# A change to a kernel

A Trainium2 kernel in raw Bass. Each change is traced through the code before it is run; then its result is given, and at the end why.

## The inputs

The reference program's inputs, by name, type and shape:

~~~text
x: float32 [3125, 256]
src: int32 [53125]
dst: int32 [53125]
edge_weight: float32 [53125]
L0_gnn_weight_l: float32 [256, 256]
L0_gnn_bias_l: float32 [256]
L0_gnn_weight_r: float32 [256, 256]
L0_gnn_bias_r: float32 [256]
L0_ffn_gate_w: float32 [256, 8]
L0_ffn_gate_b: float32 [8]
L0_ffn_w1: float32 [8, 256, 1024]
L0_ffn_b1: float32 [8, 1024]
L0_ffn_w2: float32 [8, 1024, 256]
L0_ffn_b2: float32 [8, 256]
~~~

## The kernel

This version passes the check below. Parts that the changes do not touch are left out, as marked.

~~~python
import concourse.bass as bass
from concourse import mybir
from contextlib import ExitStack
P = 128
N_NODES, D, F_HID, N_EXP = 3125, 256, 1024, 8
N_EDGES = 53125
KD = D // P
KF = F_HID // P
NB = -(-N_NODES // P)
LAST = N_NODES - (NB - 1) * P
EP = 125
EC = N_EDGES // EP
SC = 5
CC = EC // SC
UN = 5
NG = NB // UN
PIECE = CC // NG
HALVES = ((0, (PIECE + 1) // 2), ((PIECE + 1) // 2, PIECE))
CAP = 512
NJ = CAP // P
SHORT = -(-NJ * LAST // P)
SHIFT = (NJ - SHORT) * P
REC = 6
ROUNDS = -(-(EP * CC + SHIFT) // CAP)
LW = NB * REC
SLOTS = 489
# ... lines 27 to 39 stand in the diff
    ACT = mybir.ActivationFunctionType
    AX = mybir.AxisListType
    ctx = ExitStack()
    def sb(name, shape, dt):
        return ctx.enter_context(nc.sbuf_tensor(name, shape, dt))
# ... lines 45 to 52 left out
    def sem(name):
        return ctx.enter_context(nc.semaphore(name))
    with ctx:
        ident = sb("ident", [P, P], f32)
        before = sb("before", [EP, EP], bf16)
        upto = sb("upto", [P, P], bf16)
        ones = sb("ones", [P, P], bf16)
# ... lines 60 to 63 left out
        iota_i = sb("iota_i", [P, CAP], i32)
        iota_rank = sb("iota_rank", [P, CAP], f16)
        rev = sb("rev", [P, N_EXP], f32)
# ... lines 67 to 74 stand in the diff
        gb = sb("gb", [1, N_EXP], f32)
        b1_rows = sb("b1_rows", [N_EXP * KF, P], f32)
        b1_cols = sb("b1_cols", [P, N_EXP * KF], f32)
        b2_all = sb("b2_all", [P, N_EXP, D], f32)
# ... lines 79 to 86 left out
        acc = nodes[:, :].rearrange("p (n d) -> p n d", d=D)
        z_sb = nodes[:, 2 * KF * D:2 * KF * D + NT * D].rearrange("p (t d) -> p t d", d=D)
        early = region("early", 2 * NB * D)
        parts = {}
        def place(name, at, words, dt=f32):
            parts[name] = (at, at + words)
            assert at + words <= 2 * NB * D
            return early[:, at:at + words] if dt == f32 else placed(name, "early", at, words, dt)
# ... lines 95 to 101 stand in the diff
        odd = place("odd", parts["xnT"][1], 6 * D).bitcast(i32).rearrange("p (i t d) -> p i t d", i=3, t=2)
        stats = sb("stats", [P, UN, 6], f32)
        moments = sb("moments", [P, NB, 2], f32)
        rstd = sb("rstd", [P, NB, 1], f32)
        moments2 = sb("moments2", [P, UN, 2], f32)
        rstd2 = sb("rstd2", [P, UN, 1], f32)
        xn = sb("xn", [P, UN, D], f32)
        xt = sb("xt", [P, UN, D], f32)
        xr = xn
# ... lines 111 to 117 stand in the diff
        rank_top = sb("rank_top", [EP, 1], f32)
        rank_new = sb("rank_new", [1, 1], f32)
        rank_run = sb("rank_run", [1, 1], f32)
        rank_max = sb("rank_max", [1, 1], i32)
# ... lines 122 to 132 left out
        t_dst = sb("t_dst", [P, (SC + 1) * NB * NJ], u32)
        tmp_dst = sb("tmp_dst", [P, NJ, NB], f32)
        t_src = sb("t_src", [P, (SC + 1) * NB * NJ], f32)
# ... lines 136 to 150 stand in the diff
            return ps_sort[:, i, :] if i < 4 else bank[i - 4][:, :]
        HL = (4, 5, 6, 4, 5)
        AG = (4, 5, 6, 4, 5)
        TP = (0, 1, 2, 3, 0)
# ... lines 155 to 170 stand in the diff
        R = {n: sem("more_" + n) for n in ("rank_ready row_ready sort_used sort_done table_ready idx_ready hot_ready "
# ... lines 172 to 180 stand in the diff
            eng.sem_inc(S["passed"], 1)
        def record_rows(eng, s, g, c0, c1):
# ... lines 183 to 188 left out
        def more_rounds(eng, free, body):
            eng.wait_ge(S["max_ready"], SC)
            largest = eng.value_load(rank_max[0:1, 0:1], min_val=0, max_val=EP * CC + SHIFT)
            with eng.If(largest > CAP):
                eng.wait_ge(S["calm"], 1)
                for name, n in free:
                    eng.sem_inc(R[name], n)
# ... lines 196 to 204 left out
        def _(sp):
# ... lines 206 to 210 left out
            for rows, edge in ((e_src, src), (e_dst, dst), (e_w, edge_weight)):
                sp.dma_start(rows[:, :], edge.rearrange("(p c) -> p c", c=EC)).then_inc(S["edges_in"], 16)
            for g in range(1, NG):
                load_x(g)
            sp.wait_ge(S["consts2"], 1)
            sp.dma_start(acc[0:LAST, NB - 1, :], x[(NB - 1) * P:N_NODES, :]).then_inc(s_x[NG - 1], 16)
            for k in range(KD):
                sp.dma_start(wlr[:, k, D:2 * D], weight_r[k * P:(k + 1) * P, :]).then_inc(S["more_in"], 16)
            sp.dma_start(bias[:, 0, :], bias_l[None, :]).then_inc(S["more_in"], 16)
            sp.dma_start(bias[:, 1, :], bias_r[None, :]).then_inc(S["more_in"], 16)
            sp.dma_start(gw[:, :, :], gate_w.rearrange("(k p) e -> p k e", p=P)).then_inc(S["more_in"], 16)
            sp.dma_start(gb[:, :], gate_b[None, :]).then_inc(S["more_in"], 16)
            sp.dma_start(b1_rows[:, :], b1.rearrange("e (f p) -> (e f) p", p=P)).then_inc(S["more_in"], 16)
            with sp.Fori(0, NG) as g:
                sp.wait_ge(S["h_evac"], g * UN + 2 * UN)
                sp.dma_start(h_rows[bass.ds(g * (UN * P), UN * P), :].rearrange("(n p) d -> p n d", p=P),
                             h_sb[:, bass.ds(g * UN, UN), :]).then_inc(S["h_stored"], 16)
# ... lines 228 to 236 stand in the diff
            def load_w1(e):
                sp.dma_start(w1_raw.rearrange("p (k f) -> p k f", k=KD),
                             w1[bass.ds(e, 1)].rearrange("a (k p) f -> p (a k) f", p=P)).then_inc(S["w1_in"], 16)
            def load_w2(e):
                sp.dma_start(w2_raw.rearrange("p (f d) -> p f d", f=KF),
# ... lines 242 to 273 stand in the diff
            pool.memset(ident[:, :], 0.0)
            pool.memset(before[:, :], 1.0)
            pool.memset(upto[:, :], 1.0)
            pool.iota(iota_block[:, :], pattern=[[1, NB]], base=0, channel_multiplier=0,
                      allow_small_or_imprecise_dtypes=True)
            pool.iota(iota_node[:, :], pattern=[[1, P]], base=0, channel_multiplier=0,
                      allow_small_or_imprecise_dtypes=True)
# ... lines 281 to 286 stand in the diff
            pool.memset(ones_row[:, :], 1.0)
            pool.memset(run[:, :], 1.0)
            pool.memset(fills[:, 0, :], 0.0)
# ... lines 290 to 294 left out
            pool.affine_select(out=ident[:, :], in_=ident[:, :], compare_op=ALU.not_equal, fill=1.0,
                               base=0, pattern=[[-1, P]], channel_multiplier=1)
            pool.affine_select(out=before[:, :], in_=before[:, :], compare_op=ALU.is_gt, fill=0.0,
# ... lines 298 to 305 stand in the diff
            pool.tensor_copy(rec[:, :, 3], e_w[:, :])
            pool.drain()
            pool.tensor_tensor(w_rest, e_w[:, :], rec[:, :, 3], ALU.subtract)
# ... lines 309 to 313 left out
            def rows(g):
# ... lines 315 to 322 left out
            def gathers(Q, n, us=range(UN), short=False):
                for u in us:
                    after(pool, Q["idx_ready"], n * UN + (u + 1))
                    for j in range(SHORT if short and u == UN - 1 else NJ):
# ... lines 327 to 342 stand in the diff
                    gathers(S, g + s * NG)
                gathers(S, s * NG + (NG - 1), short=True)
            def more(s, k):
# ... lines 346 to 365 stand in the diff
                                   w1_parts[:, 0, :, :].rearrange("p k f -> p (k f)").bitcast(f32), ALU.subtract
                                   ).then_inc(S["w1_split"], 1)
            def split_w2(e, s):
                after(pool, S["w2_hi"], e + 1)
# ... lines 370 to 396 stand in the diff
                for s in range(2):
                    expert(2 * q + (1 + s), 1 - s)
# ... lines 399 to 404 stand in the diff
                act.dma_start(wlr[:, k, 0:D], weight_l[k * P:(k + 1) * P, :]).then_inc(S["w_in"], 16)
            act.sem_inc(S["xt_ready"], UN)
            act.sem_inc(S["h_evac"], UN)
# ... lines 408 to 411 left out
            for g in range(NG):
                for t in range(g * UN, (g + 1) * UN):
                    act.wait_ge(S["tp_ready"], UN + t + 1)
                    act.activation(xT[:, t, :], b(TP[t % UN])[:, 0:D], ACT.Copy).then_inc(S["xt_ready"], 1)
# ... lines 416 to 449 left out
            act.wait_ge(S["table_ready"], SC)
            for u in range(UN):
                copy_idx(S, (SC - 1) * NG, (SC - 1) * NG, u)
            def exponent(g):
                act.wait_ge(S["lmax_ready"], g + 1)
                act.activation(sm[:, 1, :, :], sm[:, 0, :, :], ACT.Exp).then_inc(S["exp_ready"], 1)
            def turned(g, u):
                act.wait_ge(S["tp2_ready"], g * UN + (u + 1))
# ... lines 458 to 478 stand in the diff
                act.wait_ge(S["hl_ready"], 8 * e + KF)
                act.activation(w1_parts[:, 0, :, :].rearrange("p k f -> p (k f)"), w1_raw, ACT.Copy
                               ).then_inc(S["w1_hi"], 1)
            def round_w2(e, s, again=True):
                act.wait_ge(S["w2_in"], 16 * e + 16)
                if again:
                    act.wait_ge(S["y_ready"], 2 * e - 2)
                act.activation(w2_parts[s][:, 0, :, :].rearrange("p f d -> p (f d)"), w2_raw, ACT.Copy
                               ).then_inc(S["w2_hi"], 1)
# ... lines 488 to 493 stand in the diff
                    act.wait_ge(S["tpe_ready"], 2 * e + (2 * KD + k + 1))
                    act.activation(xnT[:, 0, k, :], b(k), ACT.Copy).then_inc(S["xn_hi"], 1)
            def hidden(e):
                for f in range(KF):
                    act.wait_ge(S["hl_ready"], 8 * e + (KF + f + 1))
                    act.wait_ge(S["hid_split"], 8 * e + (f + 1))
                    bias_f = b1_cols[:, bass.ds(8 * e + f, 1)]
                    act.activation(hid[:, 0, f, 0:EVEN], b(UP[f])[:, 0:EVEN], ACT.Relu, bias=bias_f)
# ... lines 502 to 507 stand in the diff
                round_w2(e + 1, 1 - s, again)
            rows_hi(0)
            expert(0, 0, again=False)
# ... lines 511 to 515 left out
        def _(pe):
            pe.sem_inc(S["agg_done"], UN)
            pe.sem_inc(S["tp_ready"], UN)
            pe.sem_inc(S["hp_ready"], UN)
            pe.sem_inc(S["hl_ready"], KF)
            pe.sem_inc(S["tpe_ready"], 2 * KD)
            pe.sem_inc(S["sort_used"], 2)
            pe.sem_inc(S["lg_ready"], UN)
            pe.wait_ge(S["const"], 1)
            pe.wait_ge(S["w_in"], 16 * KD)
            def project(g):
                for u in range(UN):
# ... lines 528 to 530 left out
                    for k in range(KD):
                        last = pe.transpose(b(TP[u])[:, k * P:(k + 1) * P], xn[:, u, k * P:(k + 1) * P], ident[:, :])
                    last.then_inc(S["tp_ready"], 1)
                for u in range(UN):
# ... lines 535 to 537 left out
                    for k in range(KD):
                        last = pe.matmul(b(HL[u])[:, 0:D], lhsT=xT[:, t, k * P:(k + 1) * P],
                                         rhs=wlr[:, k, 0:D], start=(k == 0), stop=(k == KD - 1))
                    last.then_inc(S["hp_ready"], 1)
            def base(s):
# ... lines 543 to 549 left out
            def close_sort(Q):
                for j in range(NJ):
                    last = pe.matmul(ps_sort[:, j, 0:LW], lhsT=zero_bf[0:EP, 0:P], rhs=zero_bf[0:EP, 0:LW],
                                     start=False, stop=True)
                last.then_inc(Q["sort_done"], 1)
            def sort_piece(Q, m):
                for i, (c0, c1) in enumerate(HALVES):
                    pe.wait_ge(Q["row_ready"], 2 * m + (i + 1))
                    for c in range(c0, c1):
                        pe.wait_ge(Q["rank_ready"], m * PIECE + (c + 1))
                        for j in range(NJ):
                            last = pe.matmul(ps_sort[:, j, 0:LW], lhsT=at_rank[:, c, j * P:(j + 1) * P],
                                             rhs=at_blk[:, c, :], start=False, stop=False)
                    last.then_inc(Q["sort_used"], 1)
            def aggregate(Q, n, us=range(UN), own=False, at=None, short=False):
                for u in us:
# ... lines 566 to 581 left out
                    for j in range(tiles):
                        last = pe.matmul(b(AG[u])[:, 0:D], lhsT=hot[:, u * NJ + j, :],
# ... lines 584 to 629 left out
            def turn(g, d, u):
                pe.wait_ge(S["x2_ready"], g * UN + (u + 1))
# ... lines 632 to 638 stand in the diff
                for k in range(KD):
                    pe.matmul(LG[d][:, u, :], lhsT=xt[:, u, k * P:(k + 1) * P], rhs=gw[:, k, :],
# ... lines 641 to 660 stand in the diff
                        logits(g, d, u - 2)
# ... lines 662 to 684 stand in the diff
                pe.wait_ge(S["w1_split"], e + 1)
                pe.wait_ge(S["xn_split"], 2 * e + 4)
                for f in range(KF):
                    pe.wait_ge(S["relu_done"], 8 * e + used(UP, f))
                    for k in range(KD):
                        last = split_product(b(UP[f])[:, 0:EVEN], lambda i: w1_parts[:, i, k, f * P:(f + 1) * P],
                                             lambda i: xnT[:, i, k, 0:EVEN], k == 0, k == KD - 1)
                    last.then_inc(S["hl_ready"], 1)
            def down(e, s, h):
                pe.wait_ge(S["w2_split"], e + 1)
                pe.wait_ge(S["y_read"], 2 * e + (h + 1))
                for i in range(2):
                    t = 2 * h + i
                    for f in range(KF):
                        if t == 0:
                            pe.wait_ge(S["hid_split"], 8 * e + (f + 3))
                        last = split_product(b(DOWN[h])[:, i * D:(i + 1) * D],
# ... lines 702 to 704 left out
            def expert(e, s):
                up(e)
                turn_rows(e + 1, 1 - s)
                for h in range(2):
                    down(e, s, h)
# ... lines 710 to 718 left out
        def _(dve):
            dve.sem_inc(S["acc_added"], UN)
            dve.sem_inc(S["xt2_ready"], UN)
            dve.sem_inc(S["xn_split"], 2)
# ... lines 723 to 731 stand in the diff
            countT = count[:, :].rearrange("p (b c) -> p b c", c=CC)
            def block_hot(s):
                dve.tensor_tensor(blkT, blk[:, None, bass.ds(s * CC, CC)].broadcast_to([EP, NB, CC]),
# ... lines 735 to 836 left out
            for i, (data, op, by) in enumerate(((e_src, ALU.logical_shift_right, 7), (e_src, ALU.bitwise_and, 127),
                                                (e_dst, ALU.logical_shift_right, 4), (e_dst, ALU.bitwise_and, 15))):
                last = dve.tensor_scalar(e_bits[:, i, :], data[:, :], by, None, op)
            last.then_inc(S["bits_ready"], 1)
            normalize(0)
            spread(1)
# ... lines 843 to 848 stand in the diff
            block_hot(0)
            dve.sem_inc(S["block_ready"], 1)
# ... lines 851 to 882 left out
            def more(s, k):
# ... lines 884 to 899 left out
                dve.sem_inc(R["swept"], 1)
            more_rounds(dve, (("acc_added", UN),), more)
            dve.sem_inc(S["tail_ready"], 1)
            def smv(i):
                return sm[:, i, :, :]
# ... lines 905 to 918 stand in the diff
                dve.tensor_reduce(MAXL, LG[d], AX.X, ALU.max)
                dve.drain()
                dve.tensor_tensor(smv(0), LG[d], wide(MAXL), ALU.subtract).then_inc(S["lmax_ready"], 1)
# ... lines 922 to 932 stand in the diff
                dve.tensor_tensor(smv(3), smv(3), rev5, ALU.mult)
                dve.drain()
                dve.tensor_reduce(TOP, smv(3), AX.X, ALU.max)
# ... lines 936 to 1051 stand in the diff
_INS = ['x', 'src', 'dst', 'edge_weight', 'L0_gnn_weight_l', 'L0_gnn_bias_l', 'L0_gnn_weight_r', 'L0_gnn_bias_r',
        'L0_ffn_gate_w', 'L0_ffn_gate_b', 'L0_ffn_w1', 'L0_ffn_b1', 'L0_ffn_w2', 'L0_ffn_b2']
def kernel(**inputs):
# ... lines 1055 to 1059 left out
    arrays, args = {}, []
    for name in _INS:
        a = _np.ascontiguousarray(inputs[name])
# ... lines 1063 to 1070 stand in the diff
~~~

## The check

Each version is built for the chip and then run in the instruction-level simulator with its race detector on. The run must end, and the outputs must be finite and agree with the reference within bounds. A version can fail by a data race, a semaphore race, a deadlock, NaN or inf, wrong values, a read of memory that it has not written, or a refusal by the build. The simulator fills memory that was never written with NaN and refuses most reads of bytes that still belong to an earlier tile. The race detector takes semaphore waits and drains, with what follows from them, as order. Queue order serves between TensorE's matmuls and transposes, except in the row-tile case below; on another engine it does not order a compute instruction's write after an earlier compute instruction's read, whatever the distance. It also counts as data races, when nothing orders them, two engines on one PSUM bank and 32-partition quadrant, reads included; two matmuls from different row tiles of one tiling mode into one bank and quadrant; and two Pool instructions in which different Q7 cores both read or both write the same 16 partitions, the cores being counted from each operand's start partition. A wait on an engine's compute instruction covers its earlier compute instructions. Most reads of SBUF or PSUM bytes last written under another tensor's name are refused, padding included.

## Change 1, to the kernel above

~~~diff
--- before.py
+++ after.py
@@ -27,13 +27,14 @@
 EVEN = SLOTS + SLOTS % 2
 ROWS_E = 512
 NT = ROWS_E // P
-ROW = 2 * D + 2
+SEAT = 5
+SW = N_EXP * SEAT
 EPS = 1e-5
 FLT_MAX = 3.4028234663852886e38
 FAR = 65536.0
 assert EP * EC == N_EDGES and SC * CC == EC and NG * PIECE == CC and NG * UN == NB
 def graph_moe(nc, x, src, dst, edge_weight, weight_l, bias_l, weight_r, bias_r,
-              gate_w, gate_b, w1, b1, w2, b2, h_rows, dispatch, out):
+              gate_w, gate_b, w1, b1, w2, b2, h_rows, norm_rows, out):
     f32, f32r, bf16, f16 = mybir.dt.float32, mybir.dt.float32r, mybir.dt.bfloat16, mybir.dt.float16
     i32, u32 = mybir.dt.int32, mybir.dt.uint32
     ALU = mybir.AluOpType
@@ -67,8 +68,9 @@
         token1 = sb("token1", [P, NB], f32)
         valid = sb("valid", [P, NB], f32)
         fills = sb("fills", [P, 3, D], f32)
-        zero_row = sb("zero_row", [P, ROW], f32)
-        zero_bf = sb("zero_bf", [P, LW], bf16)
+        token_i = sb("token_i", [P, 3, NB], i32)
+        token_parts = sb("token_parts", [P, NB, 2], bf16)
+        zero_bf = sb("zero_bf", [P, max(LW, NT * SW)], bf16)
         wlr = sb("wlr", [P, KD, 2 * D], f32)
         bias = sb("bias", [1, 2, D], f32)
         gw = sb("gw", [P, KD, N_EXP], f32)
@@ -95,7 +97,9 @@
         xT = place("xT", 0, NB * D).rearrange("p (n d) -> p n d", d=D)
         h_sb = place("h", NB * D, NB * D).rearrange("p (n d) -> p n d", d=D)
         hot = place("hot", NB * D, UN * NJ * P).rearrange("p (n m) -> p n m", m=P)
-        drow = place("drow", 0, 2 * UN * ROW).rearrange("p (s u w) -> p s u w", s=2, w=ROW)
+        norm = place("norm", 0, 2 * UN * D).rearrange("p (s u d) -> p s u d", s=2, d=D)
+        at_place = place("at_place", parts["hot"][1], UN * ROWS_E // 2).bitcast(bf16).rearrange(
+            "p (u r) -> p u r", u=UN)
         full = place("full", 0, 2 * ROWS_E).rearrange("p (i t) -> p i t", i=2)
         hid = place("hid", parts["full"][1], 2 * KF * ROWS_E, f32r).rearrange("p (i f t) -> p i f t", i=2, f=KF)
         xnT = place("xnT", parts["hid"][1], 2 * KD * ROWS_E, f32r).rearrange("p (i k t) -> p i k t", i=2, k=KD)
@@ -111,7 +115,7 @@
         e_src = sb("e_src", [EP, EC], i32)
         e_dst = sb("e_dst", [EP, EC], i32)
         e_w = sb("e_w", [EP, EC], f32)
-        landed = sb("landed", [P, max(UN * NJ * D, 2 * NT * ROW)], f32)
+        landed = sb("landed", [P, UN * NJ * D], f32)
         fetched = landed[:, 0:UN * NJ * D].rearrange("p (n d) -> p n d", d=D)
         e_bits = landed[0:EP, 0:4 * EC].bitcast(i32).rearrange("p (i c) -> p i c", i=4)
         w_rest = landed[0:EP, 4 * EC:5 * EC]
@@ -136,15 +140,22 @@
         t_w = sb("t_w", [P, (SC + 1) * NB * NJ], f32)
         idx = sb("idx", [P, UN, NJ], u32)
         sm = sb("sm", [P, 8, UN, N_EXP], f32)
-        sc1 = sb("sc1", [P, 8, UN], f32)
+        sc1 = sb("sc1", [P, 5, UN], f32)
         hot_e = sb("hot_e", [P, UN, N_EXP], bf16)
         hot_sum = sb("hot_sum", [P, N_EXP], bf16)
         hot_new = sb("hot_new", [P, N_EXP], f32)
-        slot = sb("slot", [P, UN], u32)
-        xs_norm = landed[:, 0:2 * NT * D].rearrange("p (s t w) -> p s t w", s=2, t=NT)
-        xs = landed[:, 2 * NT * D:2 * NT * ROW].rearrange("p (s t w) -> p s t w", s=2, t=NT)
-        tok = sb("tok", [P, 2, NT], u32)
-        tok_f = sb("tok_f", [P, 2, NT], f32)
+        entry = sb("entry", [P, UN, SEAT], bf16)
+        entry_rest = sb("entry_rest", [P, UN], f32)
+        entries = sb("entries", [P, UN, SW], bf16)
+        seat_token = sb("seat_token", [P, N_EXP, NT], f32)
+        seat_tmp = sb("seat_tmp", [P, N_EXP, NT], f32)
+        seat_prob = sb("seat_prob", [P, N_EXP, NT], f32)
+        seat_from = sb("seat_from", [P, N_EXP, NT], u32)
+        seat_to = sb("seat_to", [P, N_EXP, NT], u32)
+        xs = landed[:, 0:2 * NT * D].rearrange("p (s t d) -> p s t d", s=2, t=NT)
+        row_from = sb("row_from", [P, 2, NT], u32)
+        row_to = sb("row_to", [P, 2, NT], u32)
+        prob = sb("prob", [P, 2, NT], f32)
         bank = [pb(f"bank{i}", [P, 512]) for i in range(4, 8)]
         ps_sort = pb("ps_sort", [P, 4, 512])
         def b(i):
@@ -155,16 +166,17 @@
         TP2 = (0, 1, 0, 1, 0)
         UP, DOWN = (2, 3, 6, 7, 2, 3, 6, 7), (4, 5)
         LG = [b(i)[:, 0:UN * N_EXP].rearrange("p (u e) -> p u e", e=N_EXP) for i in (2, 7)]
-        POS = b(3)[:, 0:UN * N_EXP].rearrange("p (u e) -> p u e", e=N_EXP)
+        POS = [b(i)[:, UN * N_EXP:2 * UN * N_EXP].rearrange("p (u e) -> p u e", e=N_EXP) for i in (2, 7)]
+        SEATS = b(3)[:, 0:NT * SW]
         def used(banks, u):
             n = len(banks)
             return next(v for v in range(n + u - 1, -1, -1) if banks[v % n] == banks[u]) + 1
         names = ("const passed consts2 edges_in w_in x_in bits_ready parts_ready wparts_ready total_ready base_ready "
                  "var_ready std_ready xn_ready tp_ready xt_ready hp_ready h_evac h_stored mom_ready calm block_ready row_ready xr_ready tail_ready "
                  "blk_ready rank_ready sort_used sort_done table_ready idx_ready hot_ready agg_done "
-                 "acc_added zeroed x2_ready x1_copied tp2_ready xt2_ready lg_ready lmax_ready exp_ready "
-                 "hote_ready pos_ready slot_ready drow_free dispatched x1_out "
-                 "xs_free tpe_ready xn_hi xn_split hl_ready relu_done hid_split y_ready y_read z_ready z_free w1_in w2_in w1_hi w2_hi w1_split w2_split more_in b2_in b1_t b1_ready "
+                 "acc_added x2_ready tp2_ready xt2_ready lg_ready lmax_ready exp_ready "
+                 "hote_ready pos_ready place_ready seat_done seats_ready from_ready row_from_ready x1_out "
+                 "tpe_ready xn_hi xn_split hl_ready relu_done hid_split y_ready y_read z_ready w1_in w2_in w1_hi w2_hi w1_split w2_split more_in b2_in b1_t b1_ready "
                  "top_ready top_t max_ready").split()
         S = {n: sem(n) for n in names}
         S["fetch"] = [sem(f"fetch{u}") for u in range(UN)]
@@ -172,9 +184,8 @@
                                            "agg_done acc_added swept").split()}
         R["fetch"] = [sem(f"more_fetch{u}") for u in range(UN)]
         s_x = [sem(f"x_in{g}") for g in range(NG)]
-        s_disp = [sem(f"disp{u}") for u in range(UN)]
-        s_norm = [sem(f"norm_in{i}") for i in range(2)]
         s_xs = [sem(f"xs_in{i}") for i in range(2)]
+        s_rows = [sem(f"rows_stored{i}") for i in range(2)]
         s_out = [sem(f"out_tile{t}") for t in range(NT)]
         def after(eng, semaphore, value):
             eng.wait_ge(semaphore, value)
@@ -228,9 +239,6 @@
             sp.dma_start(b2_all[:, :, :].rearrange("p e d -> p (e d)"),
                          b2.rearrange("e d -> (e d)")[None, :].broadcast_to([P, N_EXP * D])
                          ).then_inc(S["b2_in"], 16)
-            sp.wait_ge(S["zeroed"], 1)
-            sp.dma_start(dispatch.rearrange("(n p) w -> p n w", p=P),
-                         zero_row[:, None, :].broadcast_to([P, N_EXP * NT, ROW])).then_inc(S["dispatched"], 16)
             sp.wait_ge(S["table_ready"], SC)
             sp.wait_ge(S["max_ready"], SC)
             sp.wait_ge(S["tail_ready"], 1)
@@ -242,32 +250,19 @@
                              w2[bass.ds(e, 1)].rearrange("a (f p) d -> p (a f) d", p=P)).then_inc(S["w2_in"], 16)
             load_w1(0)
             load_w2(0)
+            for g in range(NG):
+                sp.wait_ge(S["x2_ready"], (g + 1) * UN)
+                sp.dma_start(norm_rows[g * UN * P:(g + 1) * UN * P, :].rearrange("(n p) d -> p n d", p=P),
+                             norm[:, g % 2, :, :]).then_inc(s_rows[g % 2], 16)
             sp.wait_ge(S["acc_added"], SC * NB + UN)
             sp.dma_start(out[0:(NB - 1) * P, :].rearrange("(n p) d -> p n d", p=P), acc[:, 0:NB - 1, :]
                          ).then_inc(S["x1_out"], 16)
             sp.dma_start(out[(NB - 1) * P:N_NODES, :], acc[0:LAST, NB - 1, :]).then_inc(S["x1_out"], 16)
-            def rows_of(e):
-                return dispatch[bass.ds(e * ROWS_E, ROWS_E), :].rearrange("(t p) w -> p t w", p=P)
-            def load_norm(e, s):
-                sp.wait_ge(S["tpe_ready"], 2 * e + 2)
-                sp.dma_start(xs_norm[:, s, :, :], rows_of(e)[:, :, 0:D]).then_inc(s_norm[s], 16)
-            def load_rest(e, s):
-                sp.wait_ge(S["xs_free"], e + 1)
-                sp.dma_start(xs[:, s, :, :], rows_of(e)[:, :, D:]).then_inc(s_xs[s], 16)
-            sp.wait_ge(S["drow_free"], NG + 2)
-            load_norm(0, 0)
-            load_rest(0, 0)
-            def following(e, s):
-                load_norm(e + 1, 1 - s)
+            with sp.Fori(0, N_EXP - 1) as e:
                 sp.wait_ge(S["w1_split"], e + 1)
                 load_w1(e + 1)
                 sp.wait_ge(S["w2_split"], e + 1)
                 load_w2(e + 1)
-                load_rest(e + 1, 1 - s)
-            following(0, 0)
-            with sp.Fori(0, (N_EXP - 2) // 2) as q:
-                for s in range(2):
-                    following(2 * q + (1 + s), 1 - s)
         @block.gpsimd
         def _(pool):
             pool.memset(acc[:, NB - 1, :], 0.0).then_inc(S["consts2"], 1)
@@ -281,6 +276,7 @@
             pool.iota(iota_i[:, :], pattern=[[1, CAP]], base=1, channel_multiplier=0)
             pool.iota(rev[:, :], pattern=[[-1, N_EXP]], base=N_EXP, channel_multiplier=0,
                       allow_small_or_imprecise_dtypes=True)
+            pool.iota(token_i[:, 0, :], pattern=[[P, NB]], base=1, channel_multiplier=1)
             pool.iota(token1[:, :], pattern=[[P, NB]], base=1, channel_multiplier=1,
                       allow_small_or_imprecise_dtypes=True)
             pool.memset(ones[:, :], 1.0)
@@ -298,8 +294,6 @@
                                base=0, pattern=[[1, EP]], channel_multiplier=-1)
             pool.affine_select(out=upto[:, :], in_=upto[:, :], compare_op=ALU.is_ge, fill=0.0,
                                base=0, pattern=[[1, P]], channel_multiplier=-1)
-            pool.drain()
-            pool.memset(zero_row[:, :], 0.0).then_inc(S["zeroed"], 1)
             pool.drain()
             pool.sem_inc(S["const"], 1)
             pool.wait_ge(S["edges_in"], 48)
@@ -327,16 +321,6 @@
                         pool.indirect_dma_start(
                             fetched[:, u * NJ + j, :], None, h_rows,
                             bass.IndirectOffsetOnAxis(ap=idx[:, u, j:j + 1], axis=0)).then_inc(Q["fetch"][u], 16)
-            def scatters(g, d):
-                for u in range(UN):
-                    after(pool, S["slot_ready"], g + 1)
-                    pool.indirect_dma_start(
-                        dispatch, bass.IndirectOffsetOnAxis(ap=slot[:, u:u + 1], axis=0), drow[:, d, u, :], None,
-                        bounds_check=N_EXP * ROWS_E - 1, oob_is_err=False).then_inc(s_disp[u], 16)
-            def scattered(g):
-                for u in range(UN):
-                    after(pool, s_disp[u], (g + 1) * 16)
-                pool.sem_inc(S["drow_free"], 1)
             pool.wait_ge(S["h_stored"], NG * 16)
             with pool.Fori(0, SC - 1) as s:
                 with pool.Fori(0, NG - 1) as g:
@@ -346,20 +330,9 @@
                 with pool.Fori(0, NG) as g:
                     gathers(R, k * NG + g)
             more_rounds(pool, (), more)
-            gathers(S, (SC - 1) * NG)
-            pool.wait_ge(S["dispatched"], 16)
-            def route(g, d, later=True):
-                gathers(S, g + (SC - 1) * NG, range(1, UN), short=not later)
-                scatters(g - 1, 1 - d)
-                if later:
-                    gathers(S, g + ((SC - 1) * NG + 1), range(0, 1))
-                scattered(g - 1)
-            gathers(S, (SC - 1) * NG + 1, range(0, 1))
-            with pool.Fori(0, (NG - 3) // 2) as q:
-                for i in range(2):
-                    route(2 * q + (1 + i), 1 - i)
-            route(NG - 2, 1)
-            route(NG - 1, 0, later=False)
+            with pool.Fori(0, NG - 1) as g:
+                gathers(S, g + (SC - 1) * NG)
+            gathers(S, SC * NG - 1, short=True)
             def split_w1(e):
                 after(pool, S["w1_hi"], e + 1)
                 pool.tensor_tensor(w1_parts[:, 1, :, :].rearrange("p k f -> p (k f)"), w1_raw,
@@ -370,27 +343,34 @@
                 pool.tensor_tensor(w2_parts[s][:, 1, :, :].rearrange("p f d -> p (f d)"), w2_raw,
                                    w2_parts[s][:, 0, :, :].rearrange("p f d -> p (f d)").bitcast(f32), ALU.subtract
                                    ).then_inc(S["w2_split"], 1)
+            def fetch_rows(e, s):
+                after(pool, S["row_from_ready"], e + 1)
+                after(pool, S["tpe_ready"], 2 * e + 2)
+                for t in range(NT):
+                    pool.indirect_dma_start(
+                        xs[:, s, t, :], None, norm_rows,
+                        bass.IndirectOffsetOnAxis(ap=row_from[:, s, t:t + 1], axis=0)).then_inc(s_xs[s], 16)
             split_w1(0)
             split_w2(0, 0)
-            scatters(NG - 1, 0)
-            scattered(NG - 1)
+            for i in range(2):
+                pool.wait_ge(s_rows[i], 16 * len(range(i, NG, 2)))
+            fetch_rows(0, 0)
             pool.wait_ge(S["x1_out"], 32)
             def send(e, s, h):
                 after(pool, S["z_ready"], 2 * e + (h + 1))
                 for t in (2 * h, 2 * h + 1):
                     rows = P if t < NT - 1 else SLOTS - (NT - 1) * P
                     pool.indirect_dma_start(
-                        out, bass.IndirectOffsetOnAxis(ap=tok[0:rows, s, t:t + 1], axis=0),
+                        out, bass.IndirectOffsetOnAxis(ap=row_to[0:rows, s, t:t + 1], axis=0),
                         z_sb[0:rows, t, :], None,
                         bounds_check=N_NODES - 1, oob_is_err=False, compute_op=ALU.add).then_inc(s_out[t], 16)
-                for t in (2 * h, 2 * h + 1):
-                    after(pool, s_out[t], 16 * e + 16)
-                pool.sem_inc(S["z_free"], 1)
             def expert(e, s):
+                fetch_rows(e + 1, 1 - s)
                 send(e - 1, 1 - s, 0)
                 split_w1(e + 1)
                 send(e - 1, 1 - s, 1)
                 split_w2(e + 1, 1 - s)
+            fetch_rows(1, 1)
             split_w1(1)
             split_w2(1, 1)
             with pool.Fori(0, (N_EXP - 2) // 2) as q:
@@ -399,6 +379,8 @@
             for e in range(N_EXP - 2, N_EXP):
                 for h in range(2):
                     send(e, e % 2, h)
+            for t in range(NT):
+                pool.wait_ge(s_out[t], 16 * N_EXP)
         @block.scalar
         def _(act):
             for k in range(KD):
@@ -458,21 +440,16 @@
                 act.wait_ge(S["lg_ready"], g * UN + (u + 1))
                 act.activation(xt[:, u, :], b(TP2[u])[:, 0:D], ACT.Copy).then_inc(S["xt2_ready"], 1)
             def route(g, d, later=True):
-                act.wait_ge(S["drow_free"], g + 1)
                 for u in range(UN):
                     if later:
                         copy_idx(S, g + ((SC - 1) * NG + 1), g + ((SC - 1) * NG + 1), u)
-                    act.wait_ge(S["acc_added"], g * UN + ((SC - 1) * NB + UN + u + 1))
-                    act.activation(drow[:, d, u, D:2 * D], acc[:, g * UN + u, :], ACT.Copy).then_inc(S["x1_copied"], 1)
                     if u > 0:
                         turned(g, u - 1)
                     root(g * UN + (NG + u), rstd2[:, u, :])
                 turned(g, UN - 1)
                 exponent(g)
-            route(0, 0)
-            with act.Fori(0, (NG - 3) // 2) as q:
-                for i in range(2):
-                    route(2 * q + (1 + i), 1 - i)
+            for g in range(NG - 2):
+                route(g, g % 2)
             route(NG - 2, 1)
             def round_w1(e):
                 act.wait_ge(S["w1_in"], 16 * e + 16)
@@ -488,6 +465,14 @@
             round_w1(0)
             round_w2(0, 0, again=False)
             route(NG - 1, 0, later=False)
+            def row_index(e, s, again=True):
+                if again:
+                    act.wait_ge(s_xs[s], 32 * (e - s))
+                act.activation(row_from[:, s, :], seat_from[:, bass.ds(e, 1), :], ACT.Copy
+                               ).then_inc(S["row_from_ready"], 1)
+            act.wait_ge(S["from_ready"], 1)
+            row_index(0, 0, again=False)
+            row_index(1, 1, again=False)
             act.wait_ge(S["x1_out"], 32)
             def rows_hi(e):
                 for k in range(KD):
@@ -502,6 +487,8 @@
                     act.activation(full[:, f % 2, 0:EVEN], b(UP[f])[:, 0:EVEN], ACT.Relu, bias=bias_f
                                    ).then_inc(S["relu_done"], 1)
             def expert(e, s, again=True):
+                if again:
+                    row_index(e + 1, 1 - s)
                 hidden(e)
                 round_w1(e + 1)
                 rows_hi(e + 1)
@@ -632,7 +619,7 @@
                 pe.wait_ge(S["xt2_ready"], g * UN + used(TP2, u))
                 for k in range(KD):
                     last = pe.transpose(b(TP2[u])[:, k * P:(k + 1) * P],
-                                        drow[:, d, u, k * P:(k + 1) * P], ident[:, :])
+                                        norm[:, d, u, k * P:(k + 1) * P], ident[:, :])
                 last.then_inc(S["tp2_ready"], 1)
             def logits(g, d, u):
                 pe.wait_ge(S["xt2_ready"], g * UN + (UN + u + 1))
@@ -641,20 +628,31 @@
                               start=(k == 0), stop=False)
                 pe.matmul(LG[d][:, u, :], lhsT=ones_row[:, :], rhs=gb[:, :], start=False, stop=True
                           ).then_inc(S["lg_ready"], 1)
-            def position(g):
+            def position(g, d):
                 pe.wait_ge(S["hote_ready"], g + 1)
                 for u in range(UN):
-                    pe.matmul(POS[:, u, :], lhsT=ones[:, :], rhs=hot_sum[:, :], start=True, stop=False)
+                    pe.matmul(POS[d][:, u, :], lhsT=ones[:, :], rhs=hot_sum[:, :], start=True, stop=False)
                     for v in range(u):
-                        pe.matmul(POS[:, u, :], lhsT=ones[:, :], rhs=hot_e[:, v, :], start=False, stop=False)
-                    last = pe.matmul(POS[:, u, :], lhsT=upto[:, :], rhs=hot_e[:, u, :], start=False, stop=True)
+                        pe.matmul(POS[d][:, u, :], lhsT=ones[:, :], rhs=hot_e[:, v, :], start=False, stop=False)
+                    last = pe.matmul(POS[d][:, u, :], lhsT=upto[:, :], rhs=hot_e[:, u, :], start=False, stop=True)
                 last.then_inc(S["pos_ready"], 1)
+            def seats(g):
+                pe.wait_ge(S["place_ready"], g + 1)
+                for u in range(UN):
+                    for j in range(NT):
+                        last = pe.matmul(SEATS[:, j * SW:(j + 1) * SW], lhsT=at_place[:, u, j * P:(j + 1) * P],
+                                         rhs=entries[:, u, :], start=False, stop=False)
+                last.then_inc(S["seat_done"], 1)
+            def no_seats(start, stop):
+                return pe.matmul(SEATS, lhsT=zero_bf[:, 0:P], rhs=zero_bf[:, 0:NT * SW], start=start, stop=stop)
             def route(g, d, before=True, short=False):
                 n = g + (SC - 1) * NG
                 for u in range(UN):
                     aggregate(S, n, (u,), at=(SC - 1, g), short=short)
                     if u == 0 and before:
-                        position(g - 1)
+                        position(g - 1, 1 - d)
+                    if u == 1 and before:
+                        seats(g - 1)
                     if u > 0:
                         turn(g, d, u - 1)
                     if u > 1:
@@ -662,23 +660,22 @@
                 logits(g, d, UN - 2)
                 turn(g, d, UN - 1)
                 logits(g, d, UN - 1)
-            route(0, 0, before=False)
-            with pe.Fori(0, (NG - 3) // 2) as q:
-                for i in range(2):
-                    route(2 * q + (1 + i), 1 - i)
-            route(NG - 2, 1)
-            route(NG - 1, 0, short=True)
-            position(NG - 1)
+            no_seats(True, False)
+            for g in range(NG):
+                route(g, g % 2, before=(g > 0), short=(g == NG - 1))
+            position(NG - 1, 0)
+            seats(NG - 1)
+            no_seats(False, True).then_inc(S["seats_ready"], 1)
             def split_product(outp, left, right, first, last):
                 pe.matmul(outp, lhsT=left(0), rhs=right(0), start=first, stop=False)
                 pe.matmul(outp, lhsT=left(0), rhs=right(1), start=False, stop=False)
                 return pe.matmul(outp, lhsT=left(1), rhs=right(0), start=False, stop=last)
             def turn_rows(e, s):
-                pe.wait_ge(s_norm[s], 8 * (e - s) + 16)
+                pe.wait_ge(s_xs[s], 32 * (e - s) + 64)
                 pe.wait_ge(S["xn_split"], 2 * e + 2)
                 for k in range(KD):
                     for t in range(NT):
-                        last = pe.transpose(b(k)[:, t * P:(t + 1) * P], xs_norm[:, s, t, k * P:(k + 1) * P],
+                        last = pe.transpose(b(k)[:, t * P:(t + 1) * P], xs[:, s, t, k * P:(k + 1) * P],
                                             ident[:, :])
                     last.then_inc(S["tpe_ready"], 1)
             def up(e):
@@ -723,9 +720,6 @@
             dve.sem_inc(S["relu_done"], KF)
             dve.sem_inc(S["hid_split"], 2)
             dve.sem_inc(S["y_read"], 2)
-            dve.sem_inc(S["xs_free"], 2)
-            dve.sem_inc(S["z_free"], 2)
-            dve.sem_inc(S["drow_free"], 2)
             dve.memset(zero_bf[:, :], 0.0)
             dve.memset(rank_run[:, :], 0.0)
             blkT = in_blk[:, :].rearrange("p (b c) -> p b c", c=CC)
@@ -843,6 +837,10 @@
             dve.wait_ge(S["const"], 1)
             dve.tensor_copy(iota_rank[:, :], iota_i[:, :])
             dve.tensor_scalar(valid[:, :], token1[:, :], float(N_NODES), None, ALU.is_le)
+            dve.tensor_scalar(token_i[:, 1, :], token_i[:, 0, :], 4, None, ALU.logical_shift_right)
+            dve.tensor_scalar(token_i[:, 2, :], token_i[:, 0, :], 15, None, ALU.bitwise_and)
+            dve.drain()
+            dve.tensor_copy(token_parts[:, :, :].rearrange("p n i -> p i n"), token_i[:, 1:3, :])
             normalize(1)
             spread(2)
             dve.wait_ge(S["parts_ready"], 1)
@@ -905,14 +903,14 @@
             def wide(ap):
                 return ap[:, :, None].broadcast_to([P, UN, N_EXP])
             rev5 = rev[:, None, :].broadcast_to([P, UN, N_EXP])
-            MAXL, SUM, RCP, PRB, TOP, PLACE, OVER, AT = (sc1[:, i, :] for i in range(8))
+            MAXL, SUM, PRB, TOP, PLACE = (sc1[:, i, :] for i in range(5))
             def block(g, d, u, later):
                 n = g + (SC - 1) * NG
                 add_and_next(n, g, (u,), later)
                 dve.drain()
                 moment([acc[:, g * UN + u, :]], moments2[:, u:u + 1, :], rstd2[:, u:u + 1, :])
                 invert(g * UN + (NG + u), rstd2[:, u, :])
-                dve.tensor_scalar(drow[:, d, u, 0:D], acc[:, g * UN + u, :], moments2[:, u, 0:1],
+                dve.tensor_scalar(norm[:, d, u, :], acc[:, g * UN + u, :], moments2[:, u, 0:1],
                                   rstd2[:, u, :], ALU.subtract, ALU.mult).then_inc(S["x2_ready"], 1)
             def choose(g, d):
                 dve.wait_ge(S["lg_ready"], g * UN + 2 * UN)
@@ -922,11 +920,9 @@
                 dve.wait_ge(S["exp_ready"], g + 1)
                 dve.tensor_reduce(SUM, smv(1), AX.X, ALU.add)
                 dve.drain()
-                dve.reciprocal(RCP, SUM)
-                dve.drain()
-                dve.tensor_tensor(smv(2), smv(1), wide(RCP), ALU.mult)
-                dve.drain()
-                dve.tensor_reduce(PRB, smv(2), AX.X, ALU.max)
+                dve.reciprocal(PRB, SUM)
+                dve.drain()
+                dve.tensor_tensor(smv(2), smv(1), wide(PRB), ALU.mult)
                 dve.drain()
                 dve.tensor_tensor(smv(3), smv(2), wide(PRB), ALU.is_equal)
                 dve.drain()
@@ -936,116 +932,133 @@
                 dve.drain()
                 dve.tensor_tensor(smv(4), rev5, wide(TOP), ALU.is_equal)
                 dve.drain()
-                dve.tensor_tensor(smv(4), smv(4), wide(valid[:, bass.ds(g * UN, UN)]), ALU.mult)
-                dve.drain()
-                dve.tensor_copy(hot_e[:, :, :], smv(4)).then_inc(S["hote_ready"], 1)
+                dve.tensor_tensor(hot_e[:, :, :], smv(4), wide(valid[:, g * UN:(g + 1) * UN]), ALU.mult
+                                  ).then_inc(S["hote_ready"], 1)
             def queue(g, d):
+                dve.drain()
+                dve.tensor_copy(entry[:, :, 0:2], token_parts[:, g * UN:(g + 1) * UN, :])
+                dve.tensor_copy(entry[:, :, 2], PRB)
+                dve.drain()
+                dve.tensor_tensor(entry_rest[:, :], PRB, entry[:, :, 2], ALU.subtract)
+                dve.drain()
+                dve.tensor_copy(entry[:, :, 3], entry_rest[:, :])
+                dve.drain()
+                dve.tensor_tensor(entry[:, :, 4], entry_rest[:, :], entry[:, :, 3], ALU.subtract)
                 dve.wait_ge(S["pos_ready"], g + 1)
-                dve.tensor_tensor(smv(5), POS, smv(4), ALU.mult)
-                dve.tensor_reduce(hot_new[:, :], smv(4).rearrange("p u e -> p e u"), AX.X, ALU.add)
+                dve.tensor_tensor(smv(5), POS[d], hot_e[:, :, :], ALU.mult)
+                dve.tensor_reduce(hot_new[:, :], hot_e[:, :, :].rearrange("p u e -> p e u"), AX.X, ALU.add)
                 dve.drain()
                 dve.tensor_tensor(hot_sum[:, :], hot_sum[:, :], hot_new[:, :], ALU.add)
                 dve.tensor_reduce(PLACE, smv(5), AX.X, ALU.add)
-                dve.tensor_scalar(AT, TOP, -float(ROWS_E), float(N_EXP * ROWS_E - 1), ALU.mult, ALU.add)
-                dve.drain()
-                dve.tensor_tensor(AT, AT, PLACE, ALU.add)
-                dve.tensor_scalar(OVER, PLACE, float(SLOTS), FAR, ALU.is_gt, ALU.mult)
-                dve.tensor_scalar(SUM, PLACE, 0.5, FAR, ALU.is_lt, ALU.mult)
-                dve.drain()
-                dve.tensor_tensor(AT, AT, OVER, ALU.add)
-                dve.tensor_copy(drow[:, d, :, 2 * D], PRB)
-                dve.tensor_copy(drow[:, d, :, 2 * D + 1], token1[:, bass.ds(g * UN, UN)])
-                dve.drain()
-                after(dve, S["drow_free"], g + 2)
-                dve.tensor_tensor(slot[:, :], AT, SUM, ALU.add)
-                dve.drain()
-                dve.wait_ge(S["x1_copied"], g * UN + UN)
-                dve.sem_inc(S["slot_ready"], 1)
+                if g > 0:
+                    dve.wait_ge(S["seat_done"], g)
+                dve.tensor_tensor(entries[:, :, :].rearrange("p u (e i) -> p u e i", i=SEAT),
+                                  hot_e[:, :, :, None].broadcast_to([P, UN, N_EXP, SEAT]),
+                                  entry[:, :, None, :].broadcast_to([P, UN, N_EXP, SEAT]), ALU.mult)
+                dve.drain()
+                for u in range(UN):
+                    last = dve.tensor_scalar(at_place[:, u, :], iota_rank[:, 0:ROWS_E], PLACE[:, u:u + 1], None,
+                                             ALU.is_equal)
+                last.then_inc(S["place_ready"], 1)
             def route(g, d, before=True, later=True):
                 if before:
                     choose(g - 1, 1 - d)
                     queue(g - 1, 1 - d)
-                after(dve, S["drow_free"], g + 1)
+                if g > 1:
+                    dve.wait_ge(s_rows[d], 16 * (g // 2))
                 for u in range(UN):
                     block(g, d, u, later)
-            route(0, 0, before=False)
-            with dve.Fori(0, (NG - 3) // 2) as q:
-                for i in range(2):
-                    route(2 * q + (1 + i), 1 - i)
-            route(NG - 2, 1)
-            route(NG - 1, 0, later=False)
+            for g in range(NG):
+                route(g, g % 2, before=(g > 0), later=(g < NG - 1))
             choose(NG - 1, 0)
             queue(NG - 1, 0)
+            def seat(i):
+                return SEATS.rearrange("p (t e i) -> p e t i", e=N_EXP, i=SEAT)[:, :, :, i]
+            dve.wait_ge(S["seats_ready"], 1)
+            dve.tensor_scalar(seat_tmp[:, :, :], seat(0), 16.0, None, ALU.mult)
+            dve.drain()
+            dve.tensor_tensor(seat_token[:, :, :], seat_tmp[:, :, :], seat(1), ALU.add)
+            dve.drain()
+            dve.tensor_scalar(seat_from[:, :, :], seat_token[:, :, :], -1.0, 0.0, ALU.add, ALU.max
+                              ).then_inc(S["from_ready"], 1)
+            dve.tensor_scalar(seat_tmp[:, :, :], seat_token[:, :, :], 0.5, FAR, ALU.is_lt, ALU.mult)
+            dve.tensor_copy(seat_prob[:, :, :], seat(2))
+            dve.drain()
+            dve.scalar_tensor_tensor(out=seat_to[:, :, :], in0=seat_tmp[:, :, :], scalar=-1.0,
+                                     in1=seat_token[:, :, :], op0=ALU.add, op1=ALU.add)
+            for i in (3, 4):
+                dve.tensor_tensor(seat_prob[:, :, :], seat_prob[:, :, :], seat(i), ALU.add)
+                dve.drain()
             dve.wait_ge(S["b2_in"], 16)
-            dve.wait_ge(S["drow_free"], NG + 2)
+            for i in range(2):
+                dve.wait_ge(s_rows[i], 16 * len(range(i, NG, 2)))
             dve.wait_ge(S["x1_out"], 32)
             for i in range(2):
-                dve.tensor_copy(hid[:, i, :, EVEN:], fills[:, 0, None, EVEN - ROWS_E:].broadcast_to([P, KF, ROWS_E - EVEN]))
+                dve.tensor_copy(hid[:, i, :, EVEN:],
+                                fills[:, 0, None, EVEN - ROWS_E:].broadcast_to([P, KF, ROWS_E - EVEN]))
             dve.drain()
+            STEPS = 7
             def rows_rest(e):
                 for k in range(KD):
                     dve.wait_ge(S["xn_hi"], 2 * e + (k + 1))
                     dve.tensor_tensor(xnT[:, 1, k, :], b(k), xnT[:, 0, k, :].bitcast(f32), ALU.subtract
                                       ).then_inc(S["xn_split"], 1)
             def tokens(e, s):
-                dve.wait_ge(s_xs[s], 8 * (e - s) + 16)
-                dve.tensor_scalar(tok_f[:, s, :], xs[:, s, :, D + 1], 0.5, FAR, ALU.is_lt, ALU.mult)
-                dve.drain()
-                dve.scalar_tensor_tensor(out=tok_f[:, s, :], in0=tok_f[:, s, :], scalar=-1.0,
-                                         in1=xs[:, s, :, D + 1], op0=ALU.add, op1=ALU.add)
-                dve.drain()
-                dve.tensor_copy(tok[:, s, :], tok_f[:, s, :])
-            def output(e, s, h, step):
+                dve.tensor_copy(row_to[:, s, :], seat_to[:, bass.ds(e, 1), :])
+                dve.tensor_copy(prob[:, s, :], seat_prob[:, bass.ds(e, 1), :])
+                dve.drain()
+            def output(e, s, h, step, again=True):
                 z = z_sb[:, 2 * h:2 * h + 2, :]
                 if step == 0:
-                    dve.wait_ge(S["z_free"], 2 * e + (h + 1))
+                    if again:
+                        for t in (2 * h, 2 * h + 1):
+                            dve.wait_ge(s_out[t], 16 * e)
                     dve.wait_ge(S["y_ready"], 2 * e + (h + 1))
                     dve.tensor_tensor(z, b(DOWN[h])[:, :].rearrange("p (t d) -> p t d", d=D),
                                       b2_all[:, bass.ds(e, 1), :].broadcast_to([P, 2, D]), ALU.add
                                       ).then_inc(S["y_read"], 1)
                 elif step == 1:
                     for t in range(2 * h, 2 * h + 2):
-                        dve.tensor_scalar(z_sb[:, t, :], z_sb[:, t, :], xs[:, s, t, D:D + 1], None, ALU.mult)
+                        dve.tensor_scalar(z_sb[:, t, :], z_sb[:, t, :], prob[:, s, t:t + 1], None, ALU.mult)
                 elif step == 2:
                     dve.tensor_tensor(odd[:, 0, :, :], z, z, ALU.not_equal)
                 elif step == 3:
                     dve.tensor_scalar(odd[:, 1, :, :], z, FLT_MAX, None, ALU.is_gt)
                     dve.tensor_scalar(odd[:, 2, :, :], z, -FLT_MAX, None, ALU.is_lt)
-                elif step < 7:
+                else:
                     i = step - 4
-                    dve.copy_predicated(z, odd[:, i, :, :], fills[:, i, None, :].broadcast_to([P, 2, D]))
-                else:
-                    dve.tensor_scalar(z, z, 1.0, None, ALU.mult).then_inc(S["z_ready"], 1)
-            def hidden_rest(e, s, before=True):
+                    last = dve.copy_predicated(z, odd[:, i, :, :], fills[:, i, None, :].broadcast_to([P, 2, D]))
+                    if i == 2:
+                        last.then_inc(S["z_ready"], 1)
+            def hidden_rest(e, s, before=True, again=True):
                 if before:
-                    output(e - 1, 1 - s, 1, 0)
+                    output(e - 1, 1 - s, 1, 0, again)
                 for f in range(KF):
                     dve.wait_ge(S["relu_done"], 8 * e + (KF + f + 1))
                     dve.tensor_tensor(hid[:, 1, f, 0:EVEN], full[:, f % 2, 0:EVEN],
                                       hid[:, 0, f, 0:EVEN].bitcast(f32), ALU.subtract).then_inc(S["hid_split"], 1)
-                    if before and f < KF - 1:
+                    if before and f + 1 < STEPS:
                         dve.drain()
                         output(e - 1, 1 - s, 1, f + 1)
-                if before:
+            def first_tiles(e, s, again=True):
+                tokens(e, s)
+                for step in range(STEPS):
+                    output(e, s, 0, step, again)
                     dve.drain()
-                    dve.sem_inc(S["xs_free"], 1)
-            def first_tiles(e, s):
-                tokens(e, s)
-                for step in range(8):
-                    output(e, s, 0, step)
-                    dve.drain()
-            def expert(e, s):
+            def expert(e, s, again=True):
                 rows_rest(e)
-                first_tiles(e - 1, 1 - s)
-                hidden_rest(e, s)
+                first_tiles(e - 1, 1 - s, again)
+                hidden_rest(e, s, again=again)
             rows_rest(0)
             hidden_rest(0, 0, before=False)
-            with dve.Fori(0, (N_EXP - 2) // 2) as q:
+            expert(1, 1, again=False)
+            expert(2, 0)
+            with dve.Fori(1, (N_EXP - 2) // 2) as q:
                 for s in range(2):
                     expert(2 * q + (1 + s), 1 - s)
             expert(N_EXP - 1, 1)
             first_tiles(N_EXP - 1, 1)
-            for step in range(8):
+            for step in range(STEPS):
                 output(N_EXP - 1, 1, 1, step)
                 dve.drain()
     return nc
@@ -1063,8 +1076,8 @@
         arrays[f"in_{name}_dram"] = a
         args.append(nc.dram_tensor(f"in_{name}_dram", a.shape, _mybir.dt.from_np(a.dtype), kind="ExternalInput").ap())
     h_rows = nc.dram_tensor("h_rows", (NB * P, D), _mybir.dt.float32, kind="Internal").ap()
-    dispatch = nc.dram_tensor("dispatch", (N_EXP * ROWS_E, ROW), _mybir.dt.float32, kind="Internal").ap()
+    norm_rows = nc.dram_tensor("norm_rows", (NB * P, D), _mybir.dt.float32, kind="Internal").ap()
     out = nc.dram_tensor("out_0_dram", (N_NODES, D), _mybir.dt.float32, kind="ExternalOutput").ap()
-    graph_moe(nc, *args, h_rows, dispatch, out)
+    graph_moe(nc, *args, h_rows, norm_rows, out)
     r = _run(nc, [arrays], core_ids=[0])
     return r.results[0]["out_0_dram"]
~~~

### Trace

1. Hunks in order.
 - Constants: `ROW` goes, `SEAT = 5` and `SW = 40` arrive. DRAM `dispatch` becomes `norm_rows`.
 - Tensors: `zero_row` goes. `token_i`, `token_parts`, `entry`, `entries` and `seat_*` arrive. `zero_bf` grows to 160 columns.
 - Region: `drow` becomes `norm` at word 0, and `at_place` follows `hot`.
 - PSUM: `POS` moves from bank 3 to columns 40..79 of banks 2 and 7. `SEATS` takes 160 columns of bank 3.
 - SP: stores `norm` into `norm_rows`; the row loads go.
 - Pool: plain gathers, then `fetch_rows`; sends lose their trailing waits.
 - ACT: the x1 copies go, `row_index` arrives. PE: `seats`, `no_seats`. DVE: `choose`, `queue`, the seat decode, a shorter `output`.

2. Region arithmetic. `hot` is words 6400..8960. `at_place` adds 5*512/2 = 1280 and ends at 10240, within 12800. `norm` is 0..2560. `full` is 0..1024, `hid` 1024..9216, `xnT` 9216..11264.
 Is `at_place` overwritten by `hid` or `xnT` while PE reads it? DVE fills `hid` only after `seats_ready`, which follows every `seats`. ACT writes `xnT` and `hid` after `turn_rows` and `up`, which are later on PE. `at_place` over the old `h` bytes follows Pool's wait `h_stored` >= 80 through the gathers and aggregates.
 The `at_place` view is a bitcast of `early`, written and read under that one name.

3. `norm` double buffer. DVE at g=2 waits `s_rows[0]` >= 16, g=3 `s_rows[1]` >= 16, g=4 `s_rows[0]` >= 32. SP store g=2 waits `x2_ready` >= 15, reached only after DVE passed its wait of 16, so no two stores are in flight on one semaphore. PE's transposes of g-2 are covered by `lg_ready` in `choose(g - 1)`. Totals are 48 and 32, equal to `16 * len(range(i, NG, 2))`. DVE waits them before filling `hid` over `norm`, and Pool before fetching.

4. `choose`. The largest logit gives exp(0) = 1, so the top probability is the reciprocal itself, and `is_equal` against `PRB` finds the same maximum. Each dependent pair has a drain.

5. `queue`. Tokens run to 3200: the high part reaches 200, exact in bf16, and the low part 15. The probability is split into three bf16 terms. `entry[:, :, 4]` is drained before `entries` reads it. For g > 0, `seat_done` >= g precedes rewriting `entries` and `at_place`. `place_ready` rides on the last `at_place`, after the drained `entries`. `hot_sum` changes only after `pos_ready`.
 Operand shape: `entry` broadcast is three free dimensions; the Trainium skill names a tensor-tensor layout of three 3-D patterns, which fits if the partition is counted apart.

6. Slot meaning. `iota_rank` starts at 1, so place r+1 lands in row r. Invalid nodes have place 0 and match nothing. Places 490..512 gain seats, where the old code dropped them. Is one of them sent? `rows` for tile 3 is 489 - 384 = 105, so rows 489 upward stay unsent. Empty seats give token 0: `seat_from` 0, `seat_to` 65535, above the bounds check.

7. Banks 2 and 7. `position(g - 1, 1 - d)` writes after `hote_ready`, when DVE has finished reading `LG[1 - d]`. Meanwhile `logits(g, d)` uses the other bank. The next `logits` in bank 1-d needs `x2_ready` of route g+1, which DVE issues after `queue(g - 1)`. A `start=True` there clears bits of finished sums only.

8. Bank 3 at its end. DVE reads `seat(2..4)` after `from_ready`; does `up(0)` overwrite bank 3 meanwhile? `up(0)` waits `xn_split` >= 4: the preset 2 plus two from `rows_rest(0)`, which DVE issues after all seat reads. That wait covers them.

9. Bank 3 at its start. `no_seats(True, False)` writes it with no wait of its own. The old first write, `position(0)`, sat behind `hote_ready`. `ps_sort[:, 3, :]` holds the last sort, read when the table is formed. Are those reads ordered first? PE's visible helper `more_rounds` waits `max_ready` >= SC, but its call on PE, `base`, and the DVE table lines are left out. The printed lines do not settle whether PE has an order after the table reads here. It stays an open risk of a data race.

10. Fetch counts. Four gathers add 64 to `s_xs[s]`. `turn_rows(0)` waits 64, `turn_rows(2)` 128, `turn_rows(7)` on s=1 waits 256. `fetch_rows(2)` waits `tpe_ready` >= 6, preset 4 plus `turn_rows(0)`, so `xs[0]` is free. `row_index(2, 0)` waits `s_xs[0]` >= 64 before changing `row_from`. ACT issues it at experts 1..6, giving rows 2..7, eight in all.

11. Shape. `seat_from[:, bass.ds(e, 1), :]` is [P,1,4] copied into [P,4], and `tokens` does likewise. Element counts agree; whether the builder wants equal ranks, the Trainium skill does not say.

12. Sends. `output` for e waits `s_out[t]` >= 16e at step 0, so `z_sb` is free; e=0 skips it. `tokens(2, 0)` rewrites `row_to[0]`: `first_tiles(1)` waited 16 on tiles 0 and 1, and `hidden_rest(2)` 16 on tiles 2 and 3, so send 0 is finished. `tokens(7, 1)` follows waits of 96, so send 5 has ended. Sends now overlap more, but each token has one expert and one slot, so the accumulates meet no shared row.

13. `STEPS = 7`: in `hidden_rest`, f = 0..5 runs steps 1..6. `z_ready` rises on the third predicated copy, with a drain between steps.

14. Cycles. Pool `fetch_rows(2)` needs only the start of ACT expert 1 and `turn_rows(0)`. Its `split_w1(2)` needs ACT `round_w1(2)`, after `hidden(1)`, which depends on DVE `hidden_rest(1)`; neither needs that Pool step. In routing, PE `seats(g - 1)` comes after aggregate u=1, whose `hot` DVE made in the route before. SP reaches its `norm` store after `tail_ready`, ahead of DVE's first `s_rows` wait. No cycle shows.

15. Weighing: buffers, counts and values close. The riskiest new access is the opening `no_seats` in bank 3, whose order depends on left-out lines; next comes the [P,1,4] copy. At the other end of bank 3, `xn_split` >= 4 closes `up(0)`. With no printed line showing a failure, a pass is forecast; if it fails, a data race on bank 3 is likeliest.

Verdict before the run: it passes the check (chance of passing: 66 in 100).

### Result

The version passed the check.

## Why change 1 passed

A near version failed with a semaphore race:

~~~text
SemaphoreRace: DVE (I-7673) waits for semaphore $147 rows_stored >= 16, which can be met by SP (I-108) (incremented it to 16) and also by SP (I-110) (incremented it to 32): on hardware the wait may pass after either.
~~~

From that version to this one (the hunks that bear on the fault; 2 others are left out):

~~~diff
--- before.py
+++ after.py
@@ -186,4 +186,5 @@
         s_x = [sem(f"x_in{g}") for g in range(NG)]
         s_xs = [sem(f"xs_in{i}") for i in range(2)]
+        s_rows = [sem(f"rows_stored{i}") for i in range(2)]
         s_out = [sem(f"out_tile{t}") for t in range(NT)]
         def after(eng, semaphore, value):
@@ -253,5 +254,5 @@
                 sp.wait_ge(S["x2_ready"], (g + 1) * UN)
                 sp.dma_start(norm_rows[g * UN * P:(g + 1) * UN * P, :].rearrange("(n p) d -> p n d", p=P),
-                             norm[:, g % 2, :, :]).then_inc(S["rows_stored"], 16)
+                             norm[:, g % 2, :, :]).then_inc(s_rows[g % 2], 16)
             sp.wait_ge(S["acc_added"], SC * NB + UN)
             sp.dma_start(out[0:(NB - 1) * P, :].rearrange("(n p) d -> p n d", p=P), acc[:, 0:NB - 1, :]
@@ -352,5 +353,6 @@
             split_w1(0)
             split_w2(0, 0)
-            pool.wait_ge(S["rows_stored"], 16 * NG)
+            for i in range(2):
+                pool.wait_ge(s_rows[i], 16 * len(range(i, NG, 2)))
             fetch_rows(0, 0)
             pool.wait_ge(S["x1_out"], 32)
@@ -964,5 +966,5 @@
                     queue(g - 1, 1 - d)
                 if g > 1:
-                    dve.wait_ge(S["rows_stored"], 16 * (g - 1))
+                    dve.wait_ge(s_rows[d], 16 * (g // 2))
                 for u in range(UN):
                     block(g, d, u, later)
@@ -989,5 +991,6 @@
                 dve.drain()
             dve.wait_ge(S["b2_in"], 16)
-            dve.wait_ge(S["rows_stored"], 16 * NG)
+            for i in range(2):
+                dve.wait_ge(s_rows[i], 16 * len(range(i, NG, 2)))
             dve.wait_ge(S["x1_out"], 32)
             for i in range(2):
~~~

The place easiest to break is the reuse of the two `norm` buffers. DVE must know that the store of group g-2 has landed before `block` rewrites that half.

In the near version every store incremented one `rows_stored`, and DVE waited for `16 * (g - 1)`. At g=2 that is 16. SP needs only `x2_ready` of 5 and 10 to issue stores 0 and 1, and DVE reaches both counts before that wait, so both stores can be in flight. The message shows this: the wait of 16 can be met by I-108 or by I-110, likely stores 0 and 1.

Here the store increments `s_rows[g % 2]` and DVE waits `s_rows[d]` for `16 * (g // 2)`. Store 0 alone can bring `s_rows[0]` to 16. Store 2 needs `x2_ready` of 15, which DVE reaches only after its own wait. Groups 3 and 4 follow the same way, with waits of 16 and 32. The closing waits of 48 and 32 need every store.

The deciding rule is the one behind the message, for equal increments such as these of 16: an increment that a wait did not count must be ordered after the wait or after the increments that it counted. The Trainium skill's DMA page supports it: with two DMAs in flight on one semaphore, the later one's early engine completions can fill the count, so it asks for one semaphore per in-flight slot. No chip run is shown.

The trace in hindsight. Step 3 decided it: it showed that store 2 waits for `x2_ready` of 15, behind DVE's wait of 16, so one semaphore never has two stores in flight. The near version's failure is in exactly this place.

The trace ranked bank 3 above this access. The result settles its open doubts under the check: no race at the opening `no_seats(True, False)`, whose order rests on left-out lines, and no refusal of the [P,1,4] to [P,4] copies or of the operand shape in step 5. Steps 10 and 14 also leaned on left-out lines, for ACT's expert loop and for where `hot` is made.

To carry over. When DMA stores from a double buffer signal their completion, check whether the next store can be issued both before the wait on the earlier one has passed and before the earlier one has completed; if it can, see that each in-flight buffer has its own semaphore and that its next store is issued only after that wait or after the earlier store's completion.
